# First-layer group statistics in two batches, key norms taken straight from the input, and work moved between GpSimd and Vector

A Trainium2 kernel in raw Bass, reviewed for correctness before it was run.

## The reference

~~~python
import numpy as np
import jax
import jax.numpy as jnp
def _softmax(x, axis=-1):
    return jax.nn.softmax(x, axis=axis)
def _gelu(x):
    return jax.nn.gelu(x, approximate=True)
def _silu(x):
    return jax.nn.silu(x)
def _sigmoid(x):
    return jax.nn.sigmoid(x)
def _layernorm(x, axis=-1, eps=1e-05):
    m = jnp.mean(x, axis=axis, keepdims=True)
    v = jnp.var(x, axis=axis, keepdims=True)
    return (x - m) / jnp.sqrt(v + eps)
def _scatter_add(tgt, idx, src, axis=0):
    return tgt.at[idx].add(src)
def _segment_sum(src, seg, n):
    return jax.ops.segment_sum(src, seg, n)
kernel_name = 'mk_conv_preact_d2_conv_nhwc512_r4_f0fdc9'
def setup_inputs(seed: int=0):
    np.random.seed(seed)
    _w = jnp.asarray
    def _rec_inputs():
        import jax
        import jax.numpy as jnp
        _gk = jax.random.key(seed)
        x = 7.22e-05 + 1 * jax.random.normal(jax.random.fold_in(_gk, 1), (4, 16, 16, 128), jnp.float32)
        return x
    x = _rec_inputs()
    def _L0_conv_setup():
        import jax, jax.numpy as jnp
        import numpy as np
        EPS = 1e-07
        def _sum_pool3(x):
            return jax.lax.reduce_window(x, 0.0, jax.lax.add, (1, 3, 3, 1), (1, 1, 1, 1), 'SAME')
        key = jax.random.key(seed)
        k1, k2 = jax.random.split(key)
        B, H, W, C = (4, 16, 16, 128)
        foreground = jax.random.normal(k1, (B, H, W, C), dtype=jnp.float32)
        mask = jnp.ones((B, H, W, 1), dtype=jnp.float32)
        w_comb = jax.random.normal(k2, (2 * C, C), dtype=jnp.float32) * 0.02
        b_comb = jnp.zeros((C,), dtype=jnp.float32)
        return {'foreground': foreground, 'mask': mask, 'w_comb': w_comb, 'b_comb': b_comb}
    _L0_conv_all = _L0_conv_setup()
    _L0_conv_in = {k: v for k, v in _L0_conv_all.items() if k in ('mask', 'w_comb', 'b_comb')}
    del _L0_conv_all
    def _L1_conv_setup():
        import jax, jax.numpy as jnp
        import numpy as np
        EPS = 1e-06
        N_HEADS = 8
        def _proj_heads(x, W, b, N, D):
            B, M, T, C = x.shape
            y = jnp.einsum('bmtc,dc->bmtd', x, W) + b
            return y.reshape(B, M, T, N, D).transpose(0, 1, 3, 2, 4)
        key = jax.random.key(seed)
        ks = jax.random.split(key, 9)
        B, M, T, C = (2, 16, 64, 128)
        s = 0.02
        return {'x': jax.random.normal(ks[0], (B, M, T, C), dtype=jnp.float32), 'Wq': jax.random.normal(ks[1], (C, C), dtype=jnp.float32) * s, 'bq': jnp.zeros((C,), dtype=jnp.float32), 'Wk': jax.random.normal(ks[2], (C, C), dtype=jnp.float32) * s, 'bk': jnp.zeros((C,), dtype=jnp.float32), 'Wv': jax.random.normal(ks[3], (C, C), dtype=jnp.float32) * s, 'bv': jnp.zeros((C,), dtype=jnp.float32), 'Wp': jax.random.normal(ks[4], (C, C), dtype=jnp.float32) * s, 'bp': jnp.zeros((C,), dtype=jnp.float32)}
    _L1_conv_all = _L1_conv_setup()
    _L1_conv_in = {k: v for k, v in _L1_conv_all.items() if k in ('Wq', 'bq', 'Wk', 'bk', 'Wv', 'bv', 'Wp', 'bp')}
    del _L1_conv_all
    return {'x': x, 'L0_conv_mask': _L0_conv_in['mask'], 'L0_conv_w_comb': _L0_conv_in['w_comb'], 'L0_conv_b_comb': _L0_conv_in['b_comb'], 'L1_conv_Wq': _L1_conv_in['Wq'], 'L1_conv_bq': _L1_conv_in['bq'], 'L1_conv_Wk': _L1_conv_in['Wk'], 'L1_conv_bk': _L1_conv_in['bk'], 'L1_conv_Wv': _L1_conv_in['Wv'], 'L1_conv_bv': _L1_conv_in['bv'], 'L1_conv_Wp': _L1_conv_in['Wp'], 'L1_conv_bp': _L1_conv_in['bp']}
def reference(x, L0_conv_mask, L0_conv_w_comb, L0_conv_b_comb, L1_conv_Wq, L1_conv_bq, L1_conv_Wk, L1_conv_bk, L1_conv_Wv, L1_conv_bv, L1_conv_Wp, L1_conv_bp):
    import jax
    import jax.numpy as jnp
    def _L0_conv_ref(foreground, mask, w_comb, b_comb):
        import jax, jax.numpy as jnp
        import numpy as np
        EPS = 1e-07
        def _sum_pool3(x):
            return jax.lax.reduce_window(x, 0.0, jax.lax.add, (1, 3, 3, 1), (1, 1, 1, 1), 'SAME')
        B, H, W, C = foreground.shape
        HW = H * W
        f = foreground.reshape(B, HW, C)
        k = f + EPS
        k = k / jnp.sqrt(jnp.sum(k * k, axis=-1, keepdims=True))
        scores = jnp.einsum('bpc,bqc->bpq', f, k)
        scores = scores.reshape(B, H, W, HW)
        cnt = _sum_pool3(jnp.ones((1, H, W, 1), foreground.dtype))
        scores = _sum_pool3(scores) / cnt * 9.0
        att = jax.nn.softmax(scores, axis=-1)
        recon = jnp.einsum('bpq,bqc->bpc', att.reshape(B, HW, HW), k).reshape(B, H, W, C)
        cat = jnp.concatenate([recon, foreground], axis=-1)
        out = jnp.einsum('bhwc,cd->bhwd', cat, w_comb) + b_comb
        return out
    def _L1_conv_ref(x, Wq, bq, Wk, bk, Wv, bv, Wp, bp):
        import jax, jax.numpy as jnp
        import numpy as np
        EPS = 1e-06
        N_HEADS = 8
        def _proj_heads(x, W, b, N, D):
            B, M, T, C = x.shape
            y = jnp.einsum('bmtc,dc->bmtd', x, W) + b
            return y.reshape(B, M, T, N, D).transpose(0, 1, 3, 2, 4)
        B, M, T, C = x.shape
        N = N_HEADS
        D = C // N
        q = _proj_heads(x, Wq, bq, N, D)
        k = _proj_heads(x, Wk, bk, N, D)
        v = _proj_heads(x, Wv, bv, N, D)
        q = jax.nn.elu(q) + 1.0
        k = jax.nn.elu(k) + 1.0
        KtV = jnp.einsum('bmntd,bmnte->bmnde', k, v)
        ksum = jnp.sum(k, axis=-2)
        z = 1.0 / (jnp.einsum('bmntd,bmnd->bmnt', q, ksum) + EPS)
        KtV_colsum = jnp.sum(KtV, axis=-2)
        V = z[..., None] * KtV_colsum[..., None, :]
        V = V.transpose(0, 1, 3, 2, 4).reshape(B, M, T, N * D)
        out = jnp.einsum('bmtc,dc->bmtd', V, Wp) + bp
        return out
    def _gn(v, G=32, eps=1e-05):
        B_, H_, W_, C_ = v.shape
        g = v.reshape(B_, H_, W_, G, C_ // G)
        m = jnp.mean(g, axis=(1, 2, 4), keepdims=True)
        s = jnp.var(g, axis=(1, 2, 4), keepdims=True)
        return ((g - m) / jnp.sqrt(s + eps)).reshape(v.shape)
    def _ln_c(v, eps=1e-06):
        m = jnp.mean(v, axis=-1, keepdims=True)
        s = jnp.var(v, axis=-1, keepdims=True)
        return (v - m) / jnp.sqrt(s + eps)
    def _ln_t(v, eps=1e-05):
        m = jnp.mean(v, axis=-1, keepdims=True)
        s = jnp.var(v, axis=-1, keepdims=True)
        return (v - m) / jnp.sqrt(s + eps)
    def _to_tokens(v):
        B_, H_, W_, C_ = v.shape
        return v.reshape(B_, H_ * W_, C_)
    def _from_tokens(t, like):
        return t.reshape(like.shape)
    x = x + _L0_conv_ref(_gn(x), L0_conv_mask, L0_conv_w_comb, L0_conv_b_comb)
    x = x + _L1_conv_ref(_gn(x), L1_conv_Wq, L1_conv_bq, L1_conv_Wk, L1_conv_bk, L1_conv_Wv, L1_conv_bv, L1_conv_Wp, L1_conv_bp)
    return x
_drawn_inputs = setup_inputs
def setup_inputs(seed=0):
    import zlib
    import numpy as np
    out = dict(_drawn_inputs(seed))
    spreads = {'L0_conv_b_comb': (0.0, 0.1),
     'L1_conv_bq': (0.0, 0.8),
     'L1_conv_bk': (0.0, 0.8),
     'L1_conv_bv': (0.0, 0.319),
     'L1_conv_bp': (0.0, 0.1)}
    factors = {'L1_conv_Wq': 8.0, 'L1_conv_Wk': 8.0, 'L1_conv_Wv': 4.316}
    for name, (base, spread) in spreads.items():
        noise = np.random.default_rng([zlib.crc32(name.encode()), seed]).standard_normal(out[name].shape)
        drawn = base * np.exp(spread * noise) if base else spread * noise
        out[name] = jnp.asarray(drawn.astype(out[name].dtype))
    for name, factor in factors.items():
        out[name] = (out[name] * factor).astype(out[name].dtype)
    return out
~~~

## The kernel before

This version passed the check below.

~~~python
import numpy as np
import concourse.bass as bass
from concourse import mybir
from concourse.alu_op_type import AluOpType as ALU
from contextlib import ExitStack
F32 = mybir.dt.float32
BF16 = mybir.dt.bfloat16
ACT = mybir.ActivationFunctionType
AX = mybir.AxisListType
BATCH, H, W, C = 4, 16, 16, 128
TOK = H * W
P = 128
TT = TOK // P
GROUP = C // 32
HEADS = 8
HD = C // HEADS
ROWS = P // W
POOL_COLS = (ROWS + 1) * W
BIAS_ROWS = 96
GN_EPS = 1e-5
KEY_EPS = 1e-7
ATT_EPS = 1e-6
WEIGHTS = {}
for _name, _width in (("w_recon", C), ("w_fore", C), ("wq", C), ("wk", C), ("wv", C), ("wp", C),
                      ("b_comb", 1), ("bp", 1)):
    WEIGHTS[_name] = (sum(w for _, w in WEIGHTS.values()), _width)
WEIGHT_COLS = sum(w for _, w in WEIGHTS.values())
CONSTS = {}
for _name, _width in (("group_mean", P), ("group_rest", P), ("nine", 2), ("blocks", HEADS),
                      ("identity", P), ("window", TT * POOL_COLS)):
    CONSTS[_name] = (sum(w for _, w in CONSTS.values()), _width)
CONST_COLS = sum(w for _, w in CONSTS.values())
STATS_COLS = CONSTS["identity"][0]
def build_block(nc, x_chan, x_tok, consts, weights, bias_rows, out):
    ctx = ExitStack()
    with ctx:
        def sb(name, shape, dt=F32):
            return ctx.enter_context(nc.sbuf_tensor(name, shape, dt))
        def psum(name):
            return ctx.enter_context(nc.psum_tensor(name, [P, 512], F32))
        def sem(name):
            return ctx.enter_context(nc.semaphore(name))
        xT = sb("xT", [P, BATCH, TOK])
        xt = sb("xt", [P, BATCH, TT, C])
        cst = sb("cst", [P, CONST_COLS])
        wts = sb("wts", [P, WEIGHT_COLS])
        bias_in = sb("bias_in", [BIAS_ROWS, 3 * C])
        bias_rest = sb("bias_rest", [BIAS_ROWS, 2, 3 * C])
        bias_parts = sb("bias_parts", [BIAS_ROWS, 3, 3 * C], BF16)
        bias = sb("bias", [BIAS_ROWS, 3 * C], BF16)
        ones = sb("ones", [P, P])
        ones_b = sb("ones_b", [BIAS_ROWS, TOK], BF16)
        eps = sb("eps", [P, 3])
        raw1 = sb("raw1", [P, BATCH, 6])
        chan1 = sb("chan1", [P, BATCH, 2])
        spread1 = sb("spread1", [P, BATCH])
        mean1 = sb("mean1", [P, BATCH, 2])
        lnvar1 = sb("lnvar1", [P, BATCH])
        rstd1 = sb("rstd1", [P, BATCH])
        fT = sb("fT", [P, BATCH, TOK])
        fpT = sb("fpT", [P, BATCH, TOK])
        sqT = sb("sqT", [P, BATCH, TOK])
        lnorm = sb("lnorm", [P, BATCH, TOK])
        rnorm = sb("rnorm", [P, BATCH, TOK])
        kT = sb("kT", [P, BATCH, TOK])
        kw = sb("kw", [P, BATCH, TT, C])
        negmax = sb("negmax", [P, BATCH, TT])
        esum = sb("esum", [P, BATCH, TT])
        rsum = sb("rsum", [P, BATCH, TT])
        e = sb("e", [P, BATCH, TT, TOK])
        att = sb("att", [P, BATCH, TT, TOK])
        attT = sb("attT", [P, BATCH, TT, TOK])
        x1T = sb("x1T", [P, BATCH, TOK])
        raw2 = sb("raw2", [P, BATCH, 6])
        chan2 = sb("chan2", [P, BATCH, 2])
        spread2 = sb("spread2", [P, BATCH])
        mean2 = sb("mean2", [P, BATCH])
        lnvar2 = sb("lnvar2", [P, BATCH])
        rstd2 = sb("rstd2", [P, BATCH])
        gT = sb("gT", [P, BATCH, TOK])
        eqk = sb("eqk", [P, BATCH, 2 * TOK])
        phi = sb("phi", [P, BATCH, 2 * TOK])
        kd = sb("kd", [P, BATCH, TT * HEADS])
        kv = sb("kv", [P, BATCH, TT, C])
        sums = sb("sums", [P, BATCH, 2, H])
        qk = sb("qk", [P, BATCH, TOK])
        den = sb("den", [P, BATCH, TT * HEADS])
        z = sb("z", [P, BATCH, TT * HEADS])
        zc = sb("zc", [P, BATCH, TT, C])
        vT = sb("vT", [P, BATCH, TOK])
        yT = sb("yT", [P, BATCH, TOK])
        ps_pool = psum("ps_pool")
        ps_key = psum("ps_key")
        ps_score = psum("ps_score")
        ps_attT = psum("ps_attT")
        ps_mix = psum("ps_mix")
        ps_qk = psum("ps_qk")
        ps_v = psum("ps_v")
        ps_out = psum("ps_out")
        POOLED = ps_pool[:, 0:TOK]
        MEAN1, REST1, VAR1 = (ps_pool[:, TOK + i:TOK + i + 1] for i in range(3))
        NORM2 = ps_key[:, 0:TOK]
        KW = ps_key[:, TOK:2 * TOK]
        SCORE = ps_score[:, :].rearrange("p (t q) -> p t q", t=TT)
        ATTT = ps_attT[:, :].rearrange("p (t q) -> p t q", t=TT)
        MIX = ps_mix[:, 0:TOK]
        MEAN2, REST2, VAR2 = (ps_mix[:, TOK + i:TOK + i + 1] for i in range(3))
        Q1 = ps_qk[:, 0:TOK]
        K1 = ps_qk[:, TOK:2 * TOK]
        V = ps_v[:, 0:TOK]
        SUMS = ps_v[:, TOK:TOK + 2 * H]
        DEN = ps_v[:, TOK + 2 * H:TOK + 2 * H + TT * HEADS]
        ZT = ps_out[:, 0:TOK]
        OUT = ps_out[:, TOK:2 * TOK]
        def weight(name):
            a, n = WEIGHTS[name]
            return wts[:, a:a + n]
        def const(name):
            a, n = CONSTS[name]
            return cst[:, a:a + n]
        x_chan_in = [sem(f"x_chan_in{b}") for b in range(BATCH)]
        x_tok_in = [sem(f"x_tok_in{b}") for b in range(BATCH)]
        stats_consts_in, consts_in, weights_in, bias_in_sem = (
            sem("stats_consts_in"), sem("consts_in"), sem("weights_in"), sem("bias_in_sem"))
        ones_set, ones_b_set, eps_set = sem("ones_set"), sem("ones_b_set"), sem("eps_set")
        bias_split, bias_ready = sem("bias_split"), sem("bias_ready")
        raw1_done, chan1_done, centre1_done, mean1_done, spread1_done, var1_done, ln1_done, rstd1_done = (
            sem(n) for n in ("raw1_done", "chan1_done", "centre1_done", "mean1_done", "spread1_done",
                             "var1_done", "ln1_done", "rstd1_done"))
        pooled_done, f_done, fp_done, sq_done, norm2_done, lnorm_done, rnorm_done, key_done = (
            sem(n) for n in ("pooled_done", "f_done", "fp_done", "sq_done", "norm2_done", "lnorm_done",
                             "rnorm_done", "key_done"))
        score_done, kw_done, kw_copied, max_done, exp_done, rsum_done, att_done, attT_done, attT_copied = (
            sem(n) for n in ("score_done", "kw_done", "kw_copied", "max_done", "exp_done", "rsum_done",
                             "att_done", "attT_done", "attT_copied"))
        mix_done, x1_done = sem("mix_done"), sem("x1_done")
        raw2_done, chan2_done, centre2_done, mean2_done, spread2_done, var2_done, ln2_done, rstd2_done = (
            sem(n) for n in ("raw2_done", "chan2_done", "centre2_done", "mean2_done", "spread2_done",
                             "var2_done", "ln2_done", "rstd2_done"))
        g_done, qk_proj_done, v_proj_done, eqk_done, phi_done, kd_done, kv_done, sums_done, sums_copied = (
            sem(n) for n in ("g_done", "qk_proj_done", "v_proj_done", "eqk_done", "phi_done", "kd_done",
                             "kv_done", "sums_done", "sums_copied"))
        qk_done, den_done, den_read, z_done, zc_done, zT_done, vT_done, out_done, y_done, stored = (
            sem(n) for n in ("qk_done", "den_done", "den_read", "z_done", "zc_done", "zT_done", "vT_done", "out_done",
                             "y_done", "stored"))
        def interleave(steps, skew):
            last = max(tick for tick, _ in steps) + skew * (BATCH - 1)
            for now in range(last + 1):
                for tick, step in steps:
                    b, rest = divmod(now - tick, skew)
                    if rest == 0 and 0 <= b < BATCH:
                        step(b)
        SKEW = 12
        block = ctx.enter_context(nc.Block())
        @block.sync
        def _(sp):
            sp.dma_start(xT[:, 0, :], x_chan[:, 0, :]).then_inc(x_chan_in[0], 16)
            sp.dma_start(xt[:, 0], x_tok[:, 0]).then_inc(x_tok_in[0], 16)
            for b in range(1, BATCH):
                sp.dma_start(xT[:, b, :], x_chan[:, b, :]).then_inc(x_chan_in[b], 16)
                sp.dma_start(xt[:, b], x_tok[:, b]).then_inc(x_tok_in[b], 16)
            for b in range(BATCH):
                sp.wait_ge(y_done, b + 1)
                sp.dma_start(out[b], yT[:, b, :]).then_inc(stored, 16)
            sp.wait_ge(stored, 16 * BATCH)
        @block.gpsimd
        def _(pool):
            nc.gpsimd.memset(ones[:, :], 1.0).then_inc(ones_set, 1)
            pool.dma_start(wts[:, :], weights).then_inc(weights_in, 16)
            pool.dma_start(bias_in[:, :], bias_rows).then_inc(bias_in_sem, 16)
            nc.gpsimd.memset(ones_b[:, :], 1.0).then_inc(ones_b_set, 1)
            def normalise(b):
                pool.wait_ge(exp_done, TT * (b + 1))
                pool.wait_ge(rsum_done, b + 1)
                for t in range(TT):
                    nc.gpsimd.tensor_scalar(att[:, b, t, :], e[:, b, t, :], rsum[:, b, t:t + 1], None,
                                            ALU.mult).then_inc(att_done, 1)
            def query_times_sums(b):
                pool.wait_ge(phi_done, b + 1)
                pool.wait_ge(sums_copied, b + 1)
                nc.gpsimd.tensor_tensor(
                    qk[:, b, :].rearrange("p (h w) -> p h w", w=W),
                    phi[:, b, 0:TOK].rearrange("p (h w) -> p h w", w=W),
                    sums[:, b, 0, :].unsqueeze(2).to_broadcast([P, H, W]), ALU.mult).then_inc(qk_done, 1)
            interleave([(9, normalise), (22, query_times_sums)], SKEW)
        @block.scalar
        def _(act):
            act.dma_start(cst[:, 0:STATS_COLS], consts[:, 0:STATS_COLS]).then_inc(stats_consts_in, 16)
            act.dma_start(cst[:, STATS_COLS:], consts[:, STATS_COLS:]).then_inc(consts_in, 16)
            nc.scalar.preload_act_table_set("natural_log_exp_and_others")
            act.wait_ge(eps_set, 3)
            def rstd_first(b):
                act.wait_ge(var1_done, b + 1)
                nc.scalar.activation(lnvar1[:, b:b + 1], VAR1, ACT.Ln, bias=eps[:, 0:1]).then_inc(ln1_done, 1)
                act.wait_ge(ln1_done, b + 1)
                nc.scalar.activation(rstd1[:, b:b + 1], lnvar1[:, b:b + 1], ACT.Exp,
                                     scale=-0.5).then_inc(rstd1_done, 1)
            def squares(b):
                act.wait_ge(f_done, b + 1)
                nc.scalar.activation(sqT[:, b, :], fT[:, b, :], ACT.Square, bias=eps[:, 1:2]).then_inc(sq_done, 1)
            def key_scale(b):
                act.wait_ge(norm2_done, b + 1)
                nc.scalar.activation(lnorm[:, b, :], NORM2, ACT.Ln).then_inc(lnorm_done, 1)
                act.wait_ge(lnorm_done, b + 1)
                nc.scalar.activation(rnorm[:, b, :], lnorm[:, b, :], ACT.Exp, scale=-0.5).then_inc(rnorm_done, 1)
            def exponentials(b):
                act.wait_ge(max_done, b + 1)
                for t in range(TT):
                    nc.scalar.activation(e[:, b, t, :], SCORE[:, t, :], ACT.Exp, bias=negmax[:, b, t:t + 1],
                                         accum_out=esum[:, b, t:t + 1]).then_inc(exp_done, 1)
            def copy_kw(b):
                act.wait_ge(kw_done, b + 1)
                nc.scalar.copy(kw[:, b].rearrange("p t c -> p (t c)"), KW).then_inc(kw_copied, 1)
            def copy_attT(b):
                act.wait_ge(attT_done, b + 1)
                nc.scalar.copy(attT[:, b].rearrange("p t q -> p (t q)"), ps_attT[:, :]).then_inc(attT_copied, 1)
            def rstd_second(b):
                act.wait_ge(var2_done, b + 1)
                nc.scalar.activation(lnvar2[:, b:b + 1], VAR2, ACT.Ln, bias=eps[:, 0:1]).then_inc(ln2_done, 1)
                act.wait_ge(ln2_done, b + 1)
                nc.scalar.activation(rstd2[:, b:b + 1], lnvar2[:, b:b + 1], ACT.Exp,
                                     scale=-0.5).then_inc(rstd2_done, 1)
            def exp_qk(b):
                act.wait_ge(qk_proj_done, b + 1)
                nc.scalar.activation(eqk[:, b, :], ps_qk[:, :], ACT.Exp, bias=eps[:, 2:3]).then_inc(eqk_done, 1)
            def copy_sums(b):
                act.wait_ge(sums_done, b + 1)
                nc.scalar.copy(sums[:, b].rearrange("p s h -> p (s h)"), SUMS).then_inc(sums_copied, 1)
            def widen_reciprocals(b):
                act.wait_ge(z_done, b + 1)
                nc.scalar.copy(zc[:, b].rearrange("p t (n d) -> p (t n) d", d=HD),
                               z[:, b, :].unsqueeze(2).to_broadcast([P, TT * HEADS, HD])).then_inc(zc_done, 1)
            interleave([(23, widen_reciprocals), (2, rstd_first), (3, squares), (5, key_scale), (7, exponentials), (8, copy_kw),
                        (11, copy_attT), (15, rstd_second), (18, exp_qk), (21, copy_sums)], SKEW)
        @block.vector
        def _(dve):
            for i, value in enumerate((GN_EPS, KEY_EPS, -1.0)):
                nc.vector.memset(eps[:, i:i + 1], value).then_inc(eps_set, 1)
            def split_biases():
                dve.wait_ge(bias_in_sem, 16)
                nc.vector.tensor_copy(bias_parts[:, 0, :], bias_in[:, :]).then_inc(bias_split, 1)
                dve.wait_ge(bias_split, 1)
                nc.vector.tensor_tensor(bias_rest[:, 0, :], bias_in[:, :], bias_parts[:, 0, :],
                                        ALU.subtract).then_inc(bias_split, 1)
                dve.wait_ge(bias_split, 2)
                nc.vector.tensor_copy(bias_parts[:, 1, :], bias_rest[:, 0, :]).then_inc(bias_split, 1)
                dve.wait_ge(bias_split, 3)
                nc.vector.tensor_tensor(bias_rest[:, 1, :], bias_rest[:, 0, :], bias_parts[:, 1, :],
                                        ALU.subtract).then_inc(bias_split, 1)
                dve.wait_ge(bias_split, 4)
                nc.vector.tensor_copy(bias_parts[:, 2, :], bias_rest[:, 1, :]).then_inc(bias_split, 1)
                dve.wait_ge(bias_split, 5)
                for i in range(3):
                    nc.vector.tensor_copy(bias[32 * i:32 * i + 32, :],
                                          bias_parts[32 * i:32 * i + 32, i, :]).then_inc(bias_ready, 1)
            def channel_stats_first(b):
                dve.wait_ge(x_chan_in[b], 16)
                nc.vector.bn_stats(raw1[:, b, :], xT[:, b, :]).then_inc(raw1_done, 1)
                dve.wait_ge(raw1_done, b + 1)
                nc.vector.bn_aggr(chan1[:, b, :], raw1[:, b, :]).then_inc(chan1_done, 1)
            def group_stats_first(b):
                if b == 0:
                    dve.wait_ge(stats_consts_in, 16)
                dve.wait_ge(centre1_done, b + 1)
                nc.vector.scalar_tensor_tensor(spread1[:, b:b + 1], REST1, REST1, chan1[:, b, 1:2],
                                               ALU.mult, ALU.add).then_inc(spread1_done, 1)
                nc.vector.tensor_scalar(mean1[:, b, :], const("nine"), MEAN1, None,
                                        ALU.mult).then_inc(mean1_done, 1)
            def normalise_first(b):
                dve.wait_ge(rstd1_done, b + 1)
                dve.wait_ge(mean1_done, b + 1)
                nc.vector.tensor_scalar(fT[:, b, :], xT[:, b, :], mean1[:, b, 0:1], rstd1[:, b:b + 1],
                                        ALU.subtract, ALU.mult).then_inc(f_done, 1)
                dve.wait_ge(pooled_done, b + 1)
                nc.vector.tensor_scalar(fpT[:, b, :], POOLED, mean1[:, b, 1:2], rstd1[:, b:b + 1],
                                        ALU.subtract, ALU.mult).then_inc(fp_done, 1)
            def keys(b):
                dve.wait_ge(rnorm_done, b + 1)
                dve.wait_ge(f_done, b + 1)
                nc.vector.scalar_tensor_tensor(kT[:, b, :], fT[:, b, :], KEY_EPS, rnorm[:, b, :],
                                               ALU.add, ALU.mult).then_inc(key_done, 1)
            def row_max(b):
                dve.wait_ge(score_done, b + 1)
                nc.vector.tensor_reduce(negmax[:, b, :], SCORE, AX.X, ALU.max, negate=True).then_inc(max_done, 1)
            def row_sum(b):
                dve.wait_ge(exp_done, TT * (b + 1))
                nc.vector.reciprocal(rsum[:, b, :], esum[:, b, :]).then_inc(rsum_done, 1)
            def first_residual(b):
                if b == 0:
                    dve.wait_ge(weights_in, 16)
                dve.wait_ge(mix_done, b + 1)
                nc.vector.scalar_tensor_tensor(x1T[:, b, :], MIX, weight("b_comb"), xT[:, b, :],
                                               ALU.add, ALU.add).then_inc(x1_done, 1)
                dve.wait_ge(x1_done, b + 1)
                nc.vector.bn_stats(raw2[:, b, :], x1T[:, b, :]).then_inc(raw2_done, 1)
                dve.wait_ge(raw2_done, b + 1)
                nc.vector.bn_aggr(chan2[:, b, :], raw2[:, b, :]).then_inc(chan2_done, 1)
            def group_stats_second(b):
                dve.wait_ge(centre2_done, b + 1)
                nc.vector.scalar_tensor_tensor(spread2[:, b:b + 1], REST2, REST2, chan2[:, b, 1:2],
                                               ALU.mult, ALU.add).then_inc(spread2_done, 1)
                nc.vector.tensor_copy(mean2[:, b:b + 1], MEAN2).then_inc(mean2_done, 1)
            def normalise_second(b):
                dve.wait_ge(rstd2_done, b + 1)
                dve.wait_ge(mean2_done, b + 1)
                nc.vector.tensor_scalar(gT[:, b, :], x1T[:, b, :], mean2[:, b:b + 1], rstd2[:, b:b + 1],
                                        ALU.subtract, ALU.mult).then_inc(g_done, 1)
            def feature_map(b):
                dve.wait_ge(eqk_done, b + 1)
                nc.vector.scalar_tensor_tensor(phi[:, b, :], eqk[:, b, :], 1.0, ps_qk[:, :],
                                               ALU.min, ALU.max).then_inc(phi_done, 1)
                dve.wait_ge(phi_done, b + 1)
                nc.vector.tensor_reduce(kd[:, b, :], phi[:, b, TOK:].rearrange("p (n d) -> p n d", d=HD),
                                        AX.X, ALU.add).then_inc(kd_done, 1)
                dve.wait_ge(kd_done, b + 1)
                dve.wait_ge(v_proj_done, b + 1)
                nc.vector.tensor_tensor(
                    kv[:, b].rearrange("p t (n d) -> p (t n) d", d=HD), V.rearrange("p (n d) -> p n d", d=HD),
                    kd[:, b, :].unsqueeze(2).to_broadcast([P, TT * HEADS, HD]), ALU.mult).then_inc(kv_done, 1)
            def reciprocals(b):
                dve.wait_ge(den_done, b + 1)
                nc.vector.tensor_scalar(den[:, b, :], DEN, ATT_EPS, None, ALU.add).then_inc(den_read, 1)
                dve.wait_ge(den_read, b + 1)
                nc.vector.reciprocal(z[:, b, :], den[:, b, :]).then_inc(z_done, 1)
            def attended(b):
                dve.wait_ge(zT_done, b + 1)
                dve.wait_ge(sums_copied, b + 1)
                nc.vector.tensor_tensor(
                    vT[:, b, :].rearrange("p (h w) -> p h w", w=W), ZT.rearrange("p (h w) -> p h w", w=W),
                    sums[:, b, 1, :].unsqueeze(2).to_broadcast([P, H, W]), ALU.mult).then_inc(vT_done, 1)
            def second_residual(b):
                dve.wait_ge(out_done, b + 1)
                nc.vector.scalar_tensor_tensor(yT[:, b, :], OUT, weight("bp"), x1T[:, b, :],
                                               ALU.add, ALU.add).then_inc(y_done, 1)
            channel_stats_first(0)
            group_stats_first(0)
            split_biases()
            interleave([(0, lambda b: channel_stats_first(b) if b else None),
                        (1, lambda b: group_stats_first(b) if b else None),
                        (3, normalise_first), (5, keys), (7, row_max), (9, row_sum), (13, first_residual),
                        (14, group_stats_second), (16, normalise_second), (19, feature_map),
                        (23, reciprocals), (24, attended), (26, second_residual)], SKEW)
        @block.tensor
        def _(pe):
            def window_sums(b):
                if b == 0:
                    pe.wait_ge(consts_in, 16)
                pe.wait_ge(x_tok_in[b], 16)
                pe.wait_ge(ln1_done, b + 1)
                for t in range(TT):
                    first = t * (TOK - POOL_COLS)
                    mm = nc.tensor.matmul(POOLED[:, first:first + POOL_COLS], xt[:, b, t, :],
                                          const("window")[:, t * POOL_COLS:(t + 1) * POOL_COLS],
                                          start=(t == 0), stop=(t == TT - 1), skip_group_check=True)
                mm.then_inc(pooled_done, 1)
            def group_centre_first(b):
                if b == 0:
                    pe.wait_ge(stats_consts_in, 16)
                pe.wait_ge(chan1_done, b + 1)
                if b >= 1:
                    pe.wait_ge(fp_done, b)
                nc.tensor.matmul(MEAN1, const("group_mean"), chan1[:, b, 0:1], start=True, stop=True)
                nc.tensor.matmul(REST1, const("group_rest"), chan1[:, b, 0:1],
                                 start=True, stop=True).then_inc(centre1_done, 1)
            def group_var_first(b):
                pe.wait_ge(spread1_done, b + 1)
                pe.wait_ge(mean1_done, b + 1)
                nc.tensor.matmul(VAR1, const("group_mean"), spread1[:, b:b + 1],
                                 start=True, stop=True).then_inc(var1_done, 1)
            def key_norms(b):
                if b == 0:
                    pe.wait_ge(ones_set, 1)
                pe.wait_ge(sq_done, b + 1)
                if b >= 1:
                    pe.wait_ge(kw_copied, b)
                nc.tensor.matmul(NORM2, ones[:, :], sqT[:, b, :], start=True, stop=True).then_inc(norm2_done, 1)
            def scores(b):
                pe.wait_ge(key_done, b + 1)
                pe.wait_ge(fp_done, b + 1)
                if b >= 1:
                    pe.wait_ge(exp_done, TT * b)
                for t in range(TT):
                    mm = nc.tensor.matmul(SCORE[:, t, :], fpT[:, b, t * P:(t + 1) * P], kT[:, b, :],
                                          start=True, stop=True)
                mm.then_inc(score_done, 1)
            def keys_recon(b):
                if b == 0:
                    pe.wait_ge(weights_in, 16)
                pe.wait_ge(lnorm_done, b + 1)
                for t in range(TT):
                    mm = nc.tensor.matmul(KW[:, t * C:(t + 1) * C], kT[:, b, t * P:(t + 1) * P],
                                          weight("w_recon"), start=True, stop=True)
                mm.then_inc(kw_done, 1)
            def transpose_att(b):
                if b >= 1:
                    pe.wait_ge(attT_copied, b)
                for t in range(TT):
                    pe.wait_ge(att_done, TT * b + t + 1)
                    for s in range(TT):
                        mm = nc.tensor.transpose(ATTT[:, s, t * P:(t + 1) * P],
                                                 att[:, b, t, s * P:(s + 1) * P], const("identity"))
                mm.then_inc(attT_done, 1)
            def mix(b):
                if b >= 1:
                    pe.wait_ge(rstd2_done, b)
                    pe.wait_ge(mean2_done, b)
                nc.tensor.matmul(MIX, weight("w_fore"), fT[:, b, :], start=True, stop=False)
                pe.wait_ge(kw_copied, b + 1)
                pe.wait_ge(attT_copied, b + 1)
                for t in range(TT):
                    mm = nc.tensor.matmul(MIX, kw[:, b, t, :], attT[:, b, t, :], start=False, stop=(t == TT - 1))
                mm.then_inc(mix_done, 1)
            def group_centre_second(b):
                pe.wait_ge(chan2_done, b + 1)
                nc.tensor.matmul(MEAN2, const("group_mean"), chan2[:, b, 0:1], start=True, stop=True)
                nc.tensor.matmul(REST2, const("group_rest"), chan2[:, b, 0:1],
                                 start=True, stop=True).then_inc(centre2_done, 1)
            def group_var_second(b):
                pe.wait_ge(spread2_done, b + 1)
                pe.wait_ge(mean2_done, b + 1)
                nc.tensor.matmul(VAR2, const("group_mean"), spread2[:, b:b + 1],
                                 start=True, stop=True).then_inc(var2_done, 1)
            def projections(b):
                if b == 0:
                    pe.wait_ge(ones_b_set, 1)
                    pe.wait_ge(bias_ready, 3)
                pe.wait_ge(g_done, b + 1)
                if b >= 1:
                    pe.wait_ge(phi_done, b)
                nc.tensor.matmul(Q1, weight("wq"), gT[:, b, :], start=True, stop=False)
                nc.tensor.matmul(Q1, bias[:, 0:C], ones_b[:, :], start=False, stop=True)
                for t in range(TT):
                    out_k = K1[:, t * C:(t + 1) * C]
                    nc.tensor.matmul(out_k, gT[:, b, t * P:(t + 1) * P], weight("wk"), start=True, stop=False)
                    mm = nc.tensor.matmul(out_k, ones_b[:, 0:P], bias[:, C:2 * C], start=False, stop=True)
                mm.then_inc(qk_proj_done, 1)
                if b >= 1:
                    pe.wait_ge(den_read, b)
                for t in range(TT):
                    out_v = V[:, t * C:(t + 1) * C]
                    nc.tensor.matmul(out_v, gT[:, b, t * P:(t + 1) * P], weight("wv"), start=True, stop=False)
                    mm = nc.tensor.matmul(out_v, ones_b[:, 0:P], bias[:, 2 * C:3 * C], start=False, stop=True)
                mm.then_inc(v_proj_done, 1)
            def row_sums(b):
                pe.wait_ge(kv_done, b + 1)
                pe.wait_ge(phi_done, b + 1)
                for t in range(TT):
                    nc.tensor.matmul(SUMS[:, t * ROWS:(t + 1) * ROWS],
                                     phi[:, b, TOK + t * C:TOK + (t + 1) * C], const("blocks"),
                                     start=True, stop=True)
                    mm = nc.tensor.matmul(SUMS[:, H + t * ROWS:H + (t + 1) * ROWS], kv[:, b, t, :],
                                          const("blocks"), start=True, stop=True)
                mm.then_inc(sums_done, 1)
            def denominators(b):
                pe.wait_ge(qk_done, b + 1)
                for t in range(TT):
                    mm = nc.tensor.matmul(DEN[:, t * HEADS:(t + 1) * HEADS], qk[:, b, t * P:(t + 1) * P],
                                          const("blocks"), start=True, stop=True)
                mm.then_inc(den_done, 1)
            def spread_reciprocals(b):
                pe.wait_ge(zc_done, b + 1)
                if b >= 1:
                    pe.wait_ge(y_done, b)
                for t in range(TT):
                    mm = nc.tensor.transpose(ZT[:, t * P:(t + 1) * P], zc[:, b, t, :], const("identity"))
                mm.then_inc(zT_done, 1)
            def output_projection(b):
                pe.wait_ge(vT_done, b + 1)
                nc.tensor.matmul(OUT, weight("wp"), vT[:, b, :], start=True, stop=True).then_inc(out_done, 1)
            interleave([(0, group_centre_first), (1, group_var_first), (2, window_sums), (4, key_norms),
                        (6, scores), (7, keys_recon), (10, transpose_att), (12, mix),
                        (14, group_centre_second), (15, group_var_second), (17, projections),
                        (20, row_sums), (22, denominators), (23, spread_reciprocals),
                        (25, output_projection)], SKEW)
def shape_constants():
    eye = np.eye(P, dtype=np.float32)
    same_group = np.kron(np.eye(P // GROUP, dtype=np.float32), np.ones((GROUP, GROUP), np.float32)) / GROUP
    nine = np.tile(np.array([[1.0, 9.0]], np.float32), (P, 1))
    blocks = np.kron(np.eye(HEADS, dtype=np.float32), np.ones((HD, 1), np.float32))
    near = (np.abs(np.subtract.outer(np.arange(H), np.arange(H))) <= 1).astype(np.float32)
    line = near / near.sum(0) * 3.0
    full = np.kron(line, line)
    window = [full[t * P:(t + 1) * P, t * (TOK - POOL_COLS):t * (TOK - POOL_COLS) + POOL_COLS] for t in range(TT)]
    return np.ascontiguousarray(
        np.concatenate([same_group, eye - same_group, nine, blocks, eye] + window, axis=1).astype(np.float32))
def kernel(x, L0_conv_mask, L0_conv_w_comb, L0_conv_b_comb, L1_conv_Wq, L1_conv_bq, L1_conv_Wk, L1_conv_bk,
           L1_conv_Wv, L1_conv_bv, L1_conv_Wp, L1_conv_bp):
    import concourse.bacc as bacc
    from concourse.bass_utils import run_bass_kernel_spmd
    images = np.asarray(x).reshape(BATCH, TOK, C)
    w_comb = np.asarray(L0_conv_w_comb)
    bias_rows = np.zeros((BIAS_ROWS, 3 * C), np.float32)
    for part in range(3):
        for i, row in enumerate((L1_conv_bq, L1_conv_bk, L1_conv_bv)):
            bias_rows[32 * part, i * C:(i + 1) * C] = np.asarray(row)
    bias_rows[1, 0:2 * C] = 1.0
    arrays = {
        "x_chan": np.ascontiguousarray(images.transpose(2, 0, 1)),
        "x_tok": np.ascontiguousarray(images.reshape(BATCH, TT, P, C).transpose(2, 0, 1, 3)),
        "consts": shape_constants(),
        "weights": np.ascontiguousarray(np.concatenate(
            [w_comb[0:C], w_comb[C:2 * C], np.asarray(L1_conv_Wq).T, np.asarray(L1_conv_Wk).T,
             np.asarray(L1_conv_Wv).T, np.asarray(L1_conv_Wp).T,
             np.asarray(L0_conv_b_comb)[:, None], np.asarray(L1_conv_bp)[:, None]], axis=1)),
        "bias_rows": bias_rows,
    }
    nc = bacc.Bacc("TRN2", target_bir_lowering=False, num_devices=1)
    args = [nc.dram_tensor(name, a.shape, F32, kind="ExternalInput").ap() for name, a in arrays.items()]
    out = nc.dram_tensor("out", (BATCH, C, TOK), F32, kind="ExternalOutput").ap()
    build_block(nc, *args, out)
    got = run_bass_kernel_spmd(nc, [arrays], core_ids=[0]).results[0]["out"]
    return np.ascontiguousarray(got.transpose(0, 2, 1)).reshape(BATCH, H, W, C)
~~~

## The change

The change shortens the start of the kernel and evens out engine load. Image 0 gets its group-norm statistics alone, and images 1 to 3 then share one set of small matmuls, one `Ln`/`Exp` pair and one bias computation. The squares for the key norms are computed by ScalarE from `xT` with a per-channel scale and bias, so they no longer wait for `fT`. The bias split moves to GpSimd, and the attention normalisation moves from GpSimd to Vector.

~~~diff
--- before.py
+++ after.py
@@ -25,9 +25,9 @@
                       ("b_comb", 1), ("bp", 1)):
     WEIGHTS[_name] = (sum(w for _, w in WEIGHTS.values()), _width)
 WEIGHT_COLS = sum(w for _, w in WEIGHTS.values())
 CONSTS = {}
-for _name, _width in (("group_mean", P), ("group_rest", P), ("nine", 2), ("blocks", HEADS),
+for _name, _width in (("group_mean", P), ("group_rest", P), ("signs", 2 * BATCH), ("blocks", HEADS),
                       ("identity", P), ("window", TT * POOL_COLS)):
     CONSTS[_name] = (sum(w for _, w in CONSTS.values()), _width)
 CONST_COLS = sum(w for _, w in CONSTS.values())
 STATS_COLS = CONSTS["identity"][0]
@@ -53,9 +53,11 @@
         eps = sb("eps", [P, 3])
         raw1 = sb("raw1", [P, BATCH, 6])
         chan1 = sb("chan1", [P, BATCH, 2])
         spread1 = sb("spread1", [P, BATCH])
-        mean1 = sb("mean1", [P, BATCH, 2])
+        mean1 = sb("mean1", [P, 2, BATCH])
+        scaled1 = sb("scaled1", [P, BATCH])
+        key_bias = sb("key_bias", [P, BATCH])
         lnvar1 = sb("lnvar1", [P, BATCH])
         rstd1 = sb("rstd1", [P, BATCH])
         fT = sb("fT", [P, BATCH, TOK])
         fpT = sb("fpT", [P, BATCH, TOK])
@@ -97,9 +99,9 @@
         ps_qk = psum("ps_qk")
         ps_v = psum("ps_v")
         ps_out = psum("ps_out")
         POOLED = ps_pool[:, 0:TOK]
-        MEAN1, REST1, VAR1 = (ps_pool[:, TOK + i:TOK + i + 1] for i in range(3))
+        MEAN1, REST1, VAR1 = (ps_pool[:, TOK + BATCH * i:TOK + BATCH * (i + 1)] for i in range(3))
         NORM2 = ps_key[:, 0:TOK]
         KW = ps_key[:, TOK:2 * TOK]
         SCORE = ps_score[:, :].rearrange("p (t q) -> p t q", t=TT)
         ATTT = ps_attT[:, :].rearrange("p (t q) -> p t q", t=TT)
@@ -126,8 +128,9 @@
         bias_split, bias_ready = sem("bias_split"), sem("bias_ready")
         raw1_done, chan1_done, centre1_done, mean1_done, spread1_done, var1_done, ln1_done, rstd1_done = (
             sem(n) for n in ("raw1_done", "chan1_done", "centre1_done", "mean1_done", "spread1_done",
                              "var1_done", "ln1_done", "rstd1_done"))
+        scaled1_done, key_bias_done = sem("scaled1_done"), sem("key_bias_done")
         pooled_done, f_done, fp_done, sq_done, norm2_done, lnorm_done, rnorm_done, key_done = (
             sem(n) for n in ("pooled_done", "f_done", "fp_done", "sq_done", "norm2_done", "lnorm_done",
                              "rnorm_done", "key_done"))
         score_done, kw_done, kw_copied, max_done, exp_done, rsum_done, att_done, attT_done, attT_copied = (
@@ -168,37 +171,55 @@
             nc.gpsimd.memset(ones[:, :], 1.0).then_inc(ones_set, 1)
             pool.dma_start(wts[:, :], weights).then_inc(weights_in, 16)
             pool.dma_start(bias_in[:, :], bias_rows).then_inc(bias_in_sem, 16)
             nc.gpsimd.memset(ones_b[:, :], 1.0).then_inc(ones_b_set, 1)
-            def normalise(b):
-                pool.wait_ge(exp_done, TT * (b + 1))
-                pool.wait_ge(rsum_done, b + 1)
-                for t in range(TT):
-                    nc.gpsimd.tensor_scalar(att[:, b, t, :], e[:, b, t, :], rsum[:, b, t:t + 1], None,
-                                            ALU.mult).then_inc(att_done, 1)
+            def split_biases():
+                pool.wait_ge(bias_in_sem, 16)
+                nc.gpsimd.tensor_copy(bias_parts[:, 0, :], bias_in[:, :]).then_inc(bias_split, 1)
+                pool.wait_ge(bias_split, 1)
+                nc.gpsimd.tensor_tensor(bias_rest[:, 0, :], bias_in[:, :], bias_parts[:, 0, :],
+                                        ALU.subtract).then_inc(bias_split, 1)
+                pool.wait_ge(bias_split, 2)
+                nc.gpsimd.tensor_copy(bias_parts[:, 1, :], bias_rest[:, 0, :]).then_inc(bias_split, 1)
+                pool.wait_ge(bias_split, 3)
+                nc.gpsimd.tensor_tensor(bias_rest[:, 1, :], bias_rest[:, 0, :], bias_parts[:, 1, :],
+                                        ALU.subtract).then_inc(bias_split, 1)
+                pool.wait_ge(bias_split, 4)
+                nc.gpsimd.tensor_copy(bias_parts[:, 2, :], bias_rest[:, 1, :]).then_inc(bias_split, 1)
+                pool.wait_ge(bias_split, 5)
+                for i in range(3):
+                    nc.gpsimd.tensor_copy(bias[32 * i:32 * i + 32, :],
+                                          bias_parts[32 * i:32 * i + 32, i, :]).then_inc(bias_ready, 1)
             def query_times_sums(b):
                 pool.wait_ge(phi_done, b + 1)
                 pool.wait_ge(sums_copied, b + 1)
                 nc.gpsimd.tensor_tensor(
                     qk[:, b, :].rearrange("p (h w) -> p h w", w=W),
                     phi[:, b, 0:TOK].rearrange("p (h w) -> p h w", w=W),
                     sums[:, b, 0, :].unsqueeze(2).to_broadcast([P, H, W]), ALU.mult).then_inc(qk_done, 1)
-            interleave([(9, normalise), (22, query_times_sums)], SKEW)
+            split_biases()
+            for b in range(BATCH):
+                query_times_sums(b)
         @block.scalar
         def _(act):
             act.dma_start(cst[:, 0:STATS_COLS], consts[:, 0:STATS_COLS]).then_inc(stats_consts_in, 16)
             act.dma_start(cst[:, STATS_COLS:], consts[:, STATS_COLS:]).then_inc(consts_in, 16)
             nc.scalar.preload_act_table_set("natural_log_exp_and_others")
             act.wait_ge(eps_set, 3)
             def rstd_first(b):
+                if b > 1:
+                    return
+                some = slice(0, 1) if b == 0 else slice(1, BATCH)
                 act.wait_ge(var1_done, b + 1)
-                nc.scalar.activation(lnvar1[:, b:b + 1], VAR1, ACT.Ln, bias=eps[:, 0:1]).then_inc(ln1_done, 1)
+                nc.scalar.activation(lnvar1[:, some], VAR1[:, some], ACT.Ln, bias=eps[:, 0:1]).then_inc(ln1_done, 1)
                 act.wait_ge(ln1_done, b + 1)
-                nc.scalar.activation(rstd1[:, b:b + 1], lnvar1[:, b:b + 1], ACT.Exp,
+                nc.scalar.activation(rstd1[:, some], lnvar1[:, some], ACT.Exp,
                                      scale=-0.5).then_inc(rstd1_done, 1)
             def squares(b):
-                act.wait_ge(f_done, b + 1)
-                nc.scalar.activation(sqT[:, b, :], fT[:, b, :], ACT.Square, bias=eps[:, 1:2]).then_inc(sq_done, 1)
+                act.wait_ge(x_chan_in[b], 16)
+                act.wait_ge(key_bias_done, min(b, 1) + 1)
+                nc.scalar.activation(sqT[:, b, :], xT[:, b, :], ACT.Square, bias=key_bias[:, b:b + 1],
+                                     scale=rstd1[:, b:b + 1]).then_inc(sq_done, 1)
             def key_scale(b):
                 act.wait_ge(norm2_done, b + 1)
                 nc.scalar.activation(lnorm[:, b, :], NORM2, ACT.Ln).then_inc(lnorm_done, 1)
                 act.wait_ge(lnorm_done, b + 1)
@@ -229,63 +250,70 @@
             def widen_reciprocals(b):
                 act.wait_ge(z_done, b + 1)
                 nc.scalar.copy(zc[:, b].rearrange("p t (n d) -> p (t n) d", d=HD),
                                z[:, b, :].unsqueeze(2).to_broadcast([P, TT * HEADS, HD])).then_inc(zc_done, 1)
-            interleave([(23, widen_reciprocals), (2, rstd_first), (3, squares), (5, key_scale), (7, exponentials), (8, copy_kw),
+            rstd_first(0)
+            squares(0)
+            key_scale(0)
+            rstd_first(1)
+            for b in range(1, BATCH):
+                squares(b)
+            interleave([(23, widen_reciprocals), (5, lambda b: key_scale(b) if b else None), (7, exponentials), (8, copy_kw),
                         (11, copy_attT), (15, rstd_second), (18, exp_qk), (21, copy_sums)], SKEW)
         @block.vector
         def _(dve):
             for i, value in enumerate((GN_EPS, KEY_EPS, -1.0)):
                 nc.vector.memset(eps[:, i:i + 1], value).then_inc(eps_set, 1)
-            def split_biases():
-                dve.wait_ge(bias_in_sem, 16)
-                nc.vector.tensor_copy(bias_parts[:, 0, :], bias_in[:, :]).then_inc(bias_split, 1)
-                dve.wait_ge(bias_split, 1)
-                nc.vector.tensor_tensor(bias_rest[:, 0, :], bias_in[:, :], bias_parts[:, 0, :],
-                                        ALU.subtract).then_inc(bias_split, 1)
-                dve.wait_ge(bias_split, 2)
-                nc.vector.tensor_copy(bias_parts[:, 1, :], bias_rest[:, 0, :]).then_inc(bias_split, 1)
-                dve.wait_ge(bias_split, 3)
-                nc.vector.tensor_tensor(bias_rest[:, 1, :], bias_rest[:, 0, :], bias_parts[:, 1, :],
-                                        ALU.subtract).then_inc(bias_split, 1)
-                dve.wait_ge(bias_split, 4)
-                nc.vector.tensor_copy(bias_parts[:, 2, :], bias_rest[:, 1, :]).then_inc(bias_split, 1)
-                dve.wait_ge(bias_split, 5)
-                for i in range(3):
-                    nc.vector.tensor_copy(bias[32 * i:32 * i + 32, :],
-                                          bias_parts[32 * i:32 * i + 32, i, :]).then_inc(bias_ready, 1)
             def channel_stats_first(b):
                 dve.wait_ge(x_chan_in[b], 16)
                 nc.vector.bn_stats(raw1[:, b, :], xT[:, b, :]).then_inc(raw1_done, 1)
                 dve.wait_ge(raw1_done, b + 1)
                 nc.vector.bn_aggr(chan1[:, b, :], raw1[:, b, :]).then_inc(chan1_done, 1)
             def group_stats_first(b):
+                if b > 1:
+                    return
                 if b == 0:
                     dve.wait_ge(stats_consts_in, 16)
+                some = slice(0, 1) if b == 0 else slice(1, BATCH)
                 dve.wait_ge(centre1_done, b + 1)
-                nc.vector.scalar_tensor_tensor(spread1[:, b:b + 1], REST1, REST1, chan1[:, b, 1:2],
-                                               ALU.mult, ALU.add).then_inc(spread1_done, 1)
-                nc.vector.tensor_scalar(mean1[:, b, :], const("nine"), MEAN1, None,
-                                        ALU.mult).then_inc(mean1_done, 1)
-            def normalise_first(b):
+                for i in range(some.start, some.stop):
+                    nc.vector.scalar_tensor_tensor(spread1[:, i:i + 1], REST1[:, i:i + 1], REST1[:, i:i + 1],
+                                                   chan1[:, i, 1:2], ALU.mult, ALU.add).then_inc(spread1_done, 1)
+                nc.vector.tensor_tensor(
+                    mean1[:, :, some], MEAN1[:, some].unsqueeze(1).to_broadcast([P, 2, some.stop - some.start]),
+                    const("signs").rearrange("p (s b) -> p s b", s=2)[:, :, some], ALU.mult).then_inc(mean1_done, 1)
+            def key_biases(b):
+                if b > 1:
+                    return
+                some = slice(0, 1) if b == 0 else slice(1, BATCH)
                 dve.wait_ge(rstd1_done, b + 1)
                 dve.wait_ge(mean1_done, b + 1)
-                nc.vector.tensor_scalar(fT[:, b, :], xT[:, b, :], mean1[:, b, 0:1], rstd1[:, b:b + 1],
-                                        ALU.subtract, ALU.mult).then_inc(f_done, 1)
+                nc.vector.tensor_tensor(scaled1[:, some], mean1[:, 0, some], rstd1[:, some],
+                                        ALU.mult).then_inc(scaled1_done, 1)
+                dve.wait_ge(scaled1_done, b + 1)
+                nc.vector.tensor_scalar(key_bias[:, some], scaled1[:, some], KEY_EPS, None,
+                                        ALU.add).then_inc(key_bias_done, 1)
+            def normalise_first(b):
+                nc.vector.tensor_scalar(fT[:, b, :], xT[:, b, :], mean1[:, 0, b:b + 1], rstd1[:, b:b + 1],
+                                        ALU.add, ALU.mult).then_inc(f_done, 1)
                 dve.wait_ge(pooled_done, b + 1)
-                nc.vector.tensor_scalar(fpT[:, b, :], POOLED, mean1[:, b, 1:2], rstd1[:, b:b + 1],
-                                        ALU.subtract, ALU.mult).then_inc(fp_done, 1)
+                nc.vector.tensor_scalar(fpT[:, b, :], POOLED, mean1[:, 1, b:b + 1], rstd1[:, b:b + 1],
+                                        ALU.add, ALU.mult).then_inc(fp_done, 1)
             def keys(b):
                 dve.wait_ge(rnorm_done, b + 1)
                 dve.wait_ge(f_done, b + 1)
                 nc.vector.scalar_tensor_tensor(kT[:, b, :], fT[:, b, :], KEY_EPS, rnorm[:, b, :],
                                                ALU.add, ALU.mult).then_inc(key_done, 1)
             def row_max(b):
                 dve.wait_ge(score_done, b + 1)
                 nc.vector.tensor_reduce(negmax[:, b, :], SCORE, AX.X, ALU.max, negate=True).then_inc(max_done, 1)
-            def row_sum(b):
+            def normalise_att(b):
                 dve.wait_ge(exp_done, TT * (b + 1))
                 nc.vector.reciprocal(rsum[:, b, :], esum[:, b, :]).then_inc(rsum_done, 1)
+                dve.wait_ge(rsum_done, b + 1)
+                for t in range(TT):
+                    nc.vector.tensor_scalar(att[:, b, t, :], e[:, b, t, :], rsum[:, b, t:t + 1], None,
+                                            ALU.mult).then_inc(att_done, 1)
             def first_residual(b):
                 if b == 0:
                     dve.wait_ge(weights_in, 16)
                 dve.wait_ge(mix_done, b + 1)
@@ -333,40 +361,52 @@
                 nc.vector.scalar_tensor_tensor(yT[:, b, :], OUT, weight("bp"), x1T[:, b, :],
                                                ALU.add, ALU.add).then_inc(y_done, 1)
             channel_stats_first(0)
             group_stats_first(0)
-            split_biases()
-            interleave([(0, lambda b: channel_stats_first(b) if b else None),
-                        (1, lambda b: group_stats_first(b) if b else None),
-                        (3, normalise_first), (5, keys), (7, row_max), (9, row_sum), (13, first_residual),
+            key_biases(0)
+            normalise_first(0)
+            for b in range(1, BATCH):
+                channel_stats_first(b)
+            group_stats_first(1)
+            key_biases(1)
+            interleave([(3, lambda b: normalise_first(b) if b else None),
+                        (5, keys), (7, row_max), (9, normalise_att), (13, first_residual),
                         (14, group_stats_second), (16, normalise_second), (19, feature_map),
                         (23, reciprocals), (24, attended), (26, second_residual)], SKEW)
         @block.tensor
         def _(pe):
             def window_sums(b):
                 if b == 0:
                     pe.wait_ge(consts_in, 16)
                 pe.wait_ge(x_tok_in[b], 16)
-                pe.wait_ge(ln1_done, b + 1)
+                pe.wait_ge(ln1_done, min(b, 1) + 1)
+                if b >= 1:
+                    pe.wait_ge(fp_done, b)
                 for t in range(TT):
                     first = t * (TOK - POOL_COLS)
                     mm = nc.tensor.matmul(POOLED[:, first:first + POOL_COLS], xt[:, b, t, :],
                                           const("window")[:, t * POOL_COLS:(t + 1) * POOL_COLS],
                                           start=(t == 0), stop=(t == TT - 1), skip_group_check=True)
                 mm.then_inc(pooled_done, 1)
             def group_centre_first(b):
+                if b > 1:
+                    return
                 if b == 0:
                     pe.wait_ge(stats_consts_in, 16)
-                pe.wait_ge(chan1_done, b + 1)
-                if b >= 1:
-                    pe.wait_ge(fp_done, b)
-                nc.tensor.matmul(MEAN1, const("group_mean"), chan1[:, b, 0:1], start=True, stop=True)
-                nc.tensor.matmul(REST1, const("group_rest"), chan1[:, b, 0:1],
+                else:
+                    pe.wait_ge(fp_done, 1)
+                some = slice(0, 1) if b == 0 else slice(1, BATCH)
+                pe.wait_ge(chan1_done, some.stop)
+                nc.tensor.matmul(MEAN1[:, some], const("group_mean"), chan1[:, some, 0], start=True, stop=True)
+                nc.tensor.matmul(REST1[:, some], const("group_rest"), chan1[:, some, 0],
                                  start=True, stop=True).then_inc(centre1_done, 1)
             def group_var_first(b):
-                pe.wait_ge(spread1_done, b + 1)
+                if b > 1:
+                    return
+                some = slice(0, 1) if b == 0 else slice(1, BATCH)
+                pe.wait_ge(spread1_done, some.stop)
                 pe.wait_ge(mean1_done, b + 1)
-                nc.tensor.matmul(VAR1, const("group_mean"), spread1[:, b:b + 1],
+                nc.tensor.matmul(VAR1[:, some], const("group_mean"), spread1[:, some],
                                  start=True, stop=True).then_inc(var1_done, 1)
             def key_norms(b):
                 if b == 0:
                     pe.wait_ge(ones_set, 1)
@@ -466,24 +506,30 @@
                 mm.then_inc(zT_done, 1)
             def output_projection(b):
                 pe.wait_ge(vT_done, b + 1)
                 nc.tensor.matmul(OUT, weight("wp"), vT[:, b, :], start=True, stop=True).then_inc(out_done, 1)
-            interleave([(0, group_centre_first), (1, group_var_first), (2, window_sums), (4, key_norms),
+            group_centre_first(0)
+            group_var_first(0)
+            window_sums(0)
+            key_norms(0)
+            group_centre_first(1)
+            group_var_first(1)
+            interleave([(2, lambda b: window_sums(b) if b else None), (4, lambda b: key_norms(b) if b else None),
                         (6, scores), (7, keys_recon), (10, transpose_att), (12, mix),
                         (14, group_centre_second), (15, group_var_second), (17, projections),
                         (20, row_sums), (22, denominators), (23, spread_reciprocals),
                         (25, output_projection)], SKEW)
 def shape_constants():
     eye = np.eye(P, dtype=np.float32)
     same_group = np.kron(np.eye(P // GROUP, dtype=np.float32), np.ones((GROUP, GROUP), np.float32)) / GROUP
-    nine = np.tile(np.array([[1.0, 9.0]], np.float32), (P, 1))
+    signs = np.tile(np.array([[-1.0] * BATCH + [-9.0] * BATCH], np.float32), (P, 1))
     blocks = np.kron(np.eye(HEADS, dtype=np.float32), np.ones((HD, 1), np.float32))
     near = (np.abs(np.subtract.outer(np.arange(H), np.arange(H))) <= 1).astype(np.float32)
     line = near / near.sum(0) * 3.0
     full = np.kron(line, line)
     window = [full[t * P:(t + 1) * P, t * (TOK - POOL_COLS):t * (TOK - POOL_COLS) + POOL_COLS] for t in range(TT)]
     return np.ascontiguousarray(
-        np.concatenate([same_group, eye - same_group, nine, blocks, eye] + window, axis=1).astype(np.float32))
+        np.concatenate([same_group, eye - same_group, signs, blocks, eye] + window, axis=1).astype(np.float32))
 def kernel(x, L0_conv_mask, L0_conv_w_comb, L0_conv_b_comb, L1_conv_Wq, L1_conv_bq, L1_conv_Wk, L1_conv_bk,
            L1_conv_Wv, L1_conv_bv, L1_conv_Wp, L1_conv_bp):
     import concourse.bacc as bacc
     from concourse.bass_utils import run_bass_kernel_spmd
~~~

## The check

The check is the build for the chip, then a run in the instruction-level simulator with its race detector on. The run must end, and the outputs must be finite and agree with the reference within bounds. The ways it can end:

A. it passes
B. a data race: two accesses to the same memory (SBUF, PSUM or DRAM) that nothing orders, a PSUM bank conflict among them
C. a semaphore race: a wait that different increments can meet, or an increment or clear that is not ordered with a wait and can change what the wait sees
D. deadlock or hang: instructions wait on each other for ever, whether the build finds the cycle, the simulator stops, or the run times out
E. NaN or inf turns up in an output or on the way
F. wrong values: finite, but they differ from the reference by more than the check allows
G. a read of memory that was never written or still holds another tile's data, or an access out of bounds
H. the build refuses the kernel: no space, an operand or instruction that the hardware rules do not allow, or a check of the builder such as low-precision accumulation
I. the chip stops the program with an error

## The review, before the run

**The `ps_pool` bank** is the riskiest place. It holds `POOLED` (columns 0–255) and `MEAN1`, `REST1`, `VAR1` (four columns each from 256, 260 and 264). PE writes it, DVE and ACT read it, and the old per-image guard in `group_centre_first` is gone.
- Image 0: the centre matmuls give `centre1_done`=1 and DVE reads. `group_var_first` waits `spread1_done`≥1 and `mean1_done`≥1. ACT reads `VAR1`, and `window_sums(0)` waits `ln1_done`≥1.
- DVE reads `POOLED` after `pooled_done`, and `group_centre_first(1)` waits `fp_done`≥1.
- Second batch: the variance matmul waits `spread1_done`≥4 (1+3 increments) and `mean1_done`≥2. `window_sums(1)` waits `ln1_done`≥2.
- The new `pe.wait_ge(fp_done, b)` in `window_sums` protects `POOLED` for images 1–3. No two engines meet in this bank.

**Written bits.** The statistics matmuls with `start=True` clear the bank's bits but leave its data, as the Trainium skill's PSUM page states. None falls between the two `window_sums` matmuls of an image, so the overlap in columns 112–143 still accumulates.

**Dropped waits.**
- `squares` no longer waits `f_done`, which used to order PE behind `fT` before `mix`. That order now comes through `scores(b)`: it waits `key_done`≥b+1, and `keys(b)` waits `f_done`≥b+1.
- `normalise_first` lost its waits on `rstd1_done` and `mean1_done`. `key_biases(0)` and `key_biases(1)` make both on the same engine beforehand.
- ACT reads its own `rstd1` in `squares`. `key_bias_done` follows DVE's wait on `rstd1_done`, so the write is complete.

**Same-engine hazards.** `scaled1` is guarded by `scaled1_done`, and `rsum` in `normalise_att` by `rsum_done`. DVE's read of `chan1` in the second batch follows `centre1_done`≥2, which follows PE's wait on `chan1_done`≥4.

**GpSimd bias split.** Consecutive Pool instructions are not a barrier between cores (Trainium skill, GPSIMD Engine Reference). Each dependent step here waits `bias_split` 1 to 5. The last three copies raise `bias_ready` to 3, which `projections(0)` awaits. All operands are in SBUF, at partition starts 0, 32 and 64.

**Deadlock.**
- PE runs centre, variance, window and norm for image 0, then centre and variance for 1–3.
- ACT runs rstd(0), squares(0), key_scale(0), rstd(1), squares(1–3).
- DVE runs stats(0), biases(0), normalise(0), channel stats 1–3, stats(1), biases(1).
- Each wait points to an earlier step in this order. `rstd_first(1)` needs `var1_done`=2, which needs `fp_done`=1, which needs `ln1_done`=1 and `rstd1_done`=1, both from `rstd_first(0)`.
- Afterwards, `window_sums(1)` at PE tick 14 precedes `normalise_first(1)` at DVE tick 15. `normalise_att(1)` at 21 precedes `transpose_att(1)` at 22. Pool's `query_times_sums(0)` feeds `denominators(0)` at 22.

**Semaphore counts.** `att_done` still gets two increments per image, now from DVE in order. `sq_done` reaches 4 from ACT alone. `ln1_done`, `rstd1_done`, `var1_done`, `centre1_done`, `mean1_done` and `key_bias_done` stop at 2, and every wait uses 1, 2 or `min(b, 1) + 1`.

**Buffers.** `sqT`, `e` and `att` have a slice per image, so early squares overwrite nothing. `kw_copied` still guards `NORM2`.

**Shapes.** `mean1[:, :, some]`, the broadcast `MEAN1` and the `signs` view are all [P, 2, n] with n = 1 or 3. `signs` lies before `identity`, so `stats_consts_in` covers it, and the host concatenation keeps the same order. `chan1[:, some, 0]` is a [P, n] moving operand of stride 2. The vector op for `mean1` has one PSUM tensor input. In the `spread1` op the second `REST1` is a pointer scalar, as before.

**Numerics.** `mean1` holds −m and −9m, and the subtracts became adds. `Square(rstd*x + (KEY_EPS - m*rstd))` equals (f+ε)². The three-part bf16 split is unchanged.

**Least trusted place:** GpSimd's `tensor_tensor` subtract with one fp32 and one bf16 input, which this kernel had not run on that engine. No rule shown forbids it.

Chances: A 91%, B 3%, C 1%, D 1%, E 0.5%, F 1%, G 0.5%, H 1.5%, I 0.5%.

Forecast: A.

## The result

The version passed the check.

## Why

The result is a pass. No run with a part left out is shown, so what follows is read from the code.

**Partial batches and their thresholds.** Images 1 to 3 share one set of statistics matmuls, so semaphores count different things. `chan1_done` and `spread1_done` still count images and reach 4. `centre1_done`, `mean1_done`, `var1_done`, `ln1_done`, `rstd1_done` and `key_bias_done` count batches and stop at 2.
- The waits match: `pe.wait_ge(chan1_done, some.stop)` asks for 1, then 4, and `act.wait_ge(key_bias_done, min(b, 1) + 1)` asks for 1, 2, 2, 2.
- With `b + 1` on `chan1_done`, PE could read `chan1` of images 2 and 3 before `bn_aggr` wrote them.
- With `b + 1` on `key_bias_done`, `squares(2)` would wait for a 3 that never comes, and ACT would stop there (not run).

**The `ps_pool` bank.**
- In the first batch, `pe.wait_ge(spread1_done, some.stop)` and `pe.wait_ge(mean1_done, b + 1)` separate DVE's reads of `REST1` and `MEAN1` from PE's write of `VAR1`. `ln1_done` separates ACT's read of `VAR1` from `window_sums(0)`.
- `pe.wait_ge(fp_done, 1)` then keeps the second centre matmuls away from DVE's read of `POOLED` for image 0.
- For later images, `scores(b - 1)` stands before `window_sums(b)` in PE order and already waits `fp_done` for b. The new `pe.wait_ge(fp_done, b)` in `window_sums` therefore repeats an ordering that exists.
- No `start=True` matmul comes between the two matmuls of one `window_sums`, so the overlapping columns add up.

**Waits that were removed.**
- `normalise_first` no longer waits for `rstd1` and `mean1`, but `key_biases(0)` and `key_biases(1)` stand earlier in the DVE stream and wait for both.
- `squares` no longer carries `f_done` to PE. `keys` waits `f_done` before it raises `key_done`, and `scores(b)` waits for that ahead of `mix(b)`, which reads `fT`. `transpose_att(b)` gives a further path: it also stands before `mix(b)` and waits `att_done`, which DVE raises after `keys(b)`.

**Hoisted prologue.** ACT blocks in `rstd_first(1)` before it reaches `exponentials(0)`. That wait needs the second variance matmul, which needs DVE to have finished `normalise_first(0)`. This in turn needs `window_sums(0)`, which needs only `ln1_done` at 1, the inputs and `consts_in`. PE also passes `key_norms(0)` on the way, which needs `squares(0)`, earlier in the ACT stream. The chain passes through no ACT step that stands behind `rstd_first(1)`, so this wait closes no cycle. Placing `rstd_first(1)` ahead of `rstd_first(0)` would have closed one (not run).

**Bias split on GpSimd.** Each dependent step waits on `bias_split`, and `projections(0)` waits `bias_ready` at 3.

**Numerics.** `signs` makes `mean1` hold −m and −9m, so `ALU.add` replaces `ALU.subtract` in both normalisations. `Square` with scale `rstd1` and bias ε − m·rstd gives (f + ε)². A `signs` row left positive would have doubled the mean instead of removing it.

The pass does not show which of the overlapping waits could be dropped. Nor does it show that the GpSimd split is bit-identical to the Vector one, only that outputs stay within bounds.

## On a chip

The shown run is a simulator run, so the results of GpSimd's mixed fp32 and bf16 `tensor_tensor` and of the `Ln` and `Exp` tables on silicon are not shown. The Trainium skill's ScalarE page reports measured `exp` errors of up to 165 ULP for inputs in [1,2), and the margin left by this check's bounds is not printed.

## The review in hindsight

The forecast was right. It was decided by counting the batch semaphores, "every wait uses 1, 2 or `min(b, 1) + 1`", and by following the prologue order of PE, ACT and DVE until `rstd_first(1)` rested only on earlier steps. Finding the new path for `fT` through `keys` and `scores` accounted for the removed wait whose effect reached PE.

One statement gives a line more credit than it carries. The review says the new `pe.wait_ge(fp_done, b)` in `window_sums` "protects `POOLED` for images 1–3". In PE order `scores(0)` is at tick 6 and `window_sums(1)` at 14, `scores(1)` at 18 and `window_sums(2)` at 26, and `scores(b - 1)` already waits for `fp_done` at b. The line is harmless but not the sole guard.

The place it trusted least, the mixed-dtype subtract on GpSimd, went through the build and the run.

## What to carry to other kernels

When a per-item step becomes a step per batch, list for each semaphore whether it still counts items or now counts batches, and compare every wait on it both with its final value and with the count that the last item read behind that wait produces. When a wait is removed, look for the reads on other engines that relied on it indirectly and find the chain that now orders them. When work is hoisted in front of an interleaved schedule, write out each engine's stream and check that no chain of waits leads back to a step that stands behind the blocked one in its own stream.
